# A change to a kernel

A Trainium2 kernel in raw Bass. Each change is traced through the code before it is run; then its result is given, and at the end why.

## The inputs

The reference program's inputs, by name, type and shape:

~~~text
L0_attn_a_x: float32 [16, 1024, 256]
L0_attn_a_W_in: float32 [256, 1024]
L0_attn_a_conv_w: float32 [512, 1, 4]
L0_attn_a_W_x: float32 [512, 32]
L0_attn_a_W_dt: float32 [16, 512]
L0_attn_a_b_dt: float32 [512]
L0_attn_a_W_Bp: float32 [16, 512]
L0_attn_a_D_param: float32 [512]
L0_attn_a_W_out: float32 [512, 256]
L0_attn_b_W_attn: float32 [256, 768]
L0_attn_b_b_attn: float32 [768]
L0_attn_b_W_proj: float32 [256, 256]
L0_attn_b_b_proj: float32 [256]
L0_ffn_weight: float32 [256, 256]
L0_ffn_bias: float32 [256]
~~~

## The kernel

This version passes the check below. Parts that the changes do not touch are left out, as marked.

~~~python
from contextlib import ExitStack
import concourse.bass as bass
import numpy as np
from concourse import mybir
F32 = mybir.dt.float32
BF16 = mybir.dt.bfloat16
FP8 = mybir.dt.float8e4
I32 = mybir.dt.int32
ALU = mybir.AluOpType
ACT = mybir.ActivationFunctionType
AX = mybir.AxisListType
P = 128
BANK = 512
T, D = 1024, 256
NT = T // P
NHALF = T // BANK
TPH = NT // NHALF
KC = D // P
DI, DS, TAPS = 512, 16, 4
NC = DI // P
NH, HS = 16, 16
GH = 4
# ... lines 23 to 37 left out
LN = NT + LN_SMALL + NT
QZ = 6
NU = NT // 2
SCAN_STEPS = {"early": ("ub0", "ub1", "cap"), "late": ("clip", "decay", "scan"), "gate": ("skip", "gate")}
SCAN_LIST = [("early", c) for c in range(NC)] + [(what, c) for c in range(NC) for what in ("late", "gate")]
SCAN_AT = {what: n + 1 for n, what in enumerate((what, c) for when, c in SCAN_LIST
                                                for what in SCAN_STEPS[when])}
MAX_UNITS = [(j, qt, seg) for j in range(GH) for qt in range(NT) for seg in range(qt // TPH + 1)]
NMU = len(MAX_UNITS)
MAX_STEPS = NMU + 4
SETS = [(half, kb) for half in range(NHALF) for kb in range(TPH * (half + 1))]
NSET = len(SETS)
HALF_END = [max(i for i, v in enumerate(SETS) if v[0] == h) for h in range(NHALF)]
MAX_SETS = (0, 10), (0, 10), (0, 10), (6, 12)
PROBS = 8
E_BANK = (0, 1, 2)
W_BANK = 3
M_BANK = (4, 5)
# ... lines 56 to 62 stand in the diff
    "qk_proj": 8, "qk_read": 16, "qk_rest": 8, "qk_mid": 4, "v_proj": NU, "v_ready": NU,
    "max_scores": NG * (NMU + 1), "max_steps": NG * MAX_STEPS, "max_rows": NG * 32,
    "scores": NG * NSET * GH, "probs": NG * NSET * GH, "weighted": NG * NSET, "heads_read": NG * NHALF,
    "heads_turned": NT, "normalised": 2 * NT, "y_turned": NT, "y_ready": NT,
}
for _r in range(4):
    STEPS |= {f"ln{_r}": LN, f"turned{_r}": NU, f"feature_major{_r}": NU,
              f"branch{_r}": NU, f"residual{_r}": NU, f"bias_added{_r}": 1}
    if _r % 2:
        STEPS[f"quant{_r}"] = NHALF * QZ
STEPS["branch2"] = STEPS["residual2"] = NT
for _n in range(4):
    STEPS[f"parts_out{_n}"] = 48
    STEPS[f"stack_in{_n}"] = 16 * 2 * SLOTS
def at(name, seq, k):
    return seq * STEPS[name] + CREDIT + k
def plan(*entries):
    slots = {}
    for first, per, stage, indices in entries:
        for n, index in enumerate(indices):
            slots.setdefault(first + n // per, []).append((stage, index))
# ... lines 84 to 113 stand in the diff
    n_seq = x.shape[0]
    parts_dram = nc.dram_tensor("parts_dram", (n_seq, 4, 3, P, T), BF16, kind="Internal").ap()
    with ExitStack() as ctx:
        def sb(name, shape, dt=F32):
            return ctx.enter_context(nc.sbuf_tensor(name, shape, dt))
        sem = {n: ctx.enter_context(nc.semaphore(n)) for n in STEPS}
        weights_loaded = ctx.enter_context(nc.semaphore("weights_loaded"))
        consts_made = ctx.enter_context(nc.semaphore("consts_made"))
        rounded = ctx.enter_context(nc.semaphore("rounded"))
# ... lines 123 to 125 left out
        w_x_sb = sb("w_x_sb", [P, NC, 2 * DS])
        w_state = sb("w_state", [P, 2, DI])
        w_out_sb = sb("w_out_sb", [P, NC, D])
# ... lines 129 to 131 left out
        conv_sb = sb("conv_sb", [P, NC, TAPS])
        b_dt_sb = sb("b_dt_sb", [P, NC])
        d_sb = sb("d_sb", [P, NC])
# ... lines 135 to 143 left out
        x_in = sb("x_in", [P, NT, D])
        x_mid = sb("x_mid", [P, NT, D])
        x_att = sb("x_att", [P, NT, D])
        norm = sb("norm", [P, 2 * NT * D])
        xn = norm[:, 0:NT * D].rearrange("p (t d) -> p t d", t=NT)
        xn_t = norm[:, NT * D:].rearrange("p (k t) -> p k t", k=KC)
# ... lines 150 to 152 left out
        x_q = sb("x_q", [P, NT, D], FP8)
        stats = sb("stats", [P, NT, 6])
        small = sb("small", [P, 8, NT])
        qs = sb("qs", [P, 3, NT * NB])
        xc_pad = sb("xc_pad", [P, 2, TAPS - 1 + T])
        state_sb = xc_pad[:, 0, TAPS - 1:]
        work = sb("work", [P, 12 * T])
        u_sb = work[:, 0:4 * T].rearrange("p (c t) -> p c t", c=NC)
        z_sb = work[:, 4 * T:8 * T].rearrange("p (c t) -> p c t", c=NC)
# ... lines 162 to 167 stand in the diff
        stacks = [sb("q_stack", [P, 2 * GH, T], BF16), sb("k_stack", [P, 2 * GH, T], BF16)]
        q_stack, k_stack = stacks
        v_aug = sb("v_aug", [P, NT, NH, HS + 1])
        m_part = sb("m_part", [P, 2, GH, NT])
        m_all = sb("m_all", [P, GH * NT])
        m_split = sb("m_split", [P, 4, GH * NT], BF16)
        m_rows = sb("m_rows", [2 * GH * NT, P], BF16)
        rec = sb("rec", [P, 2, NH])
        ps = ctx.enter_context(nc.psum_tensor("ps", [P, 8, BANK], F32))
        x_view = x.rearrange("s (t p) d -> s p t d", p=P)
# ... lines 178 to 195 left out
        with nc.Block() as block:
            @block.sync
            def _(sp):
                sp.wait_ge(prep, 1)
                for dst, src in loads:
                    sp.dma_start(dst, src, allow_slow_non_contiguous=True).then_inc(weights_loaded, 16)
                for name in STEPS:
                    sp.sem_inc(sem[name], CREDIT)
                sp.wait_ge(weights_loaded, 16 * len(loads))
            @block.gpsimd
            def _(pool):
# ... lines 207 to 224 left out
            def _(dve):
# ... lines 226 to 257 left out
                done(nc.vector.tensor_copy(w_ffn_t[:], ps[:, 0, :].rearrange("p (k o) -> p k o", k=KC)))
                assert last == LAST_PREP
            @block.tensor
            def _(pe):
                pe.wait_ge(consts_made, 2)
                pe.wait_ge(prep, LAST_PREP)
                for k in range(KC):
                    for o in range(KC):
                        last = nc.tensor.transpose(ps[:, 0, k * D + o * P:k * D + (o + 1) * P],
# ... lines 267 to 288 stand in the diff
                                                       ("qk_rest", 2 * n + 2))):
                            sp.wait_ge(sem[name], at(name, s, k))
                            sp.dma_start(parts_dram[s, n, m], part[:, m, n % 2, :]
                                         ).then_inc(sem[f"parts_out{n}"], 16)
                def stack(s, g, reused=True):
                    if reused:
                        sp.wait_ge(sem["scores"], at("scores", s, (g - 1) * NSET * GH))
                    for qk in range(2):
                        n = g // 2 * 2 + qk
                        sp.wait_ge(sem[f"parts_out{n}"], at(f"parts_out{n}", s, 48))
                        for slot in range(SLOTS):
                            which = ((0, 0, 0, 1, 1, 2), (0, 1, 2, 0, 1, 0))[qk][slot]
                            rows = parts_dram[s, n, which, g % 2 * GH * HS:(g % 2 + 1) * GH * HS, :]
                            sp.dma_start(
                                stacks[qk][slot * HS:(slot + 1) * HS, g % 2 * GH:(g % 2 + 1) * GH, :],
                                rows.rearrange("(h d) t -> d h t", d=HS)).then_inc(sem[f"stack_in{g}"], 16)
                def rows(s, g):
                    sp.wait_ge(sem["max_steps"], at("max_steps", s, (g + 1) * MAX_STEPS))
                    for m in range(2):
                        sp.dma_start(q_stack[STACK + m:STACK + m + 1, g % 2 * GH:(g % 2 + 1) * GH, :],
                                     m_rows[m * GH * NT:(m + 1) * GH * NT, :]).then_inc(sem["max_rows"], 16)
# ... lines 310 to 350 stand in the diff
                        for k in range(KC):
                            for a in range(2):
                                last = nc.tensor.transpose(
                                    ps[:, F_BANK[u % 2], (2 * k + a) * P:(2 * k + a + 1) * P],
                                    xn[:, 2 * u + a, k * P:(k + 1) * P], ident[:])
                        last.then_inc(sem[f"turned{r}"], 1)
                    return unit
                def project(u, weight, half):
# ... lines 359 to 367 left out
                            last = nc.tensor.matmul(ps[:, F_BANK[u % 2], a * D:(a + 1) * D],
                                                    lhs[:, k, t * P:(t + 1) * P], weight[:, k, :],
                                                    start=k == 0, stop=k == chunks - 1)
                    return last
                def in_proj(s, u):
                    if u == 0:
                        pe.wait_ge(sem["feature_major0"], at("feature_major0", s, NU))
                    if u >= 2:
# ... lines 376 to 383 stand in the diff
                            last = nc.tensor.matmul(ps[32 * j:32 * j + 2 * DS, F_BANK[0], 0:T // 4],
                                                    w_x_sb[:, c, :], u_sb[:, c, j * T // 4:(j + 1) * T // 4],
                                                    start=c == 0, stop=c == NC - 1)
                    last.then_inc(sem["state_proj"], 1)
                def state_out(s, v):
                    c, half = divmod(v, 2)
                    if v == 0:
                        pe.wait_ge(sem["state_ready"], at("state_ready", s, 4))
# ... lines 392 to 395 left out
                    for which, name in ((0, "dt_proj"), (1, "b_proj")):
                        nc.tensor.matmul(ps[:, F_BANK[which], :], w_state[:, which, c * P:(c + 1) * P],
                                         state_sb[:, half * BANK:(half + 1) * BANK],
                                         start=True, stop=True).then_inc(sem[name], 1)
                def out_proj(s, u):
                    if u == 0:
                        pe.wait_ge(sem["scan"], at("scan", s, len(SCAN_AT)))
                    if u >= 2:
                        pe.wait_ge(sem["residual0"], at("residual0", s, u - 1))
                    tile_pair(u, u_sb, w_out_sb, NC).then_inc(sem["branch0"], 1)
                def ffn(r):
                    def unit(s, u):
                        if u == 0:
                            pe.wait_ge(sem[f"feature_major{r}"], at(f"feature_major{r}", s, NU))
# ... lines 410 to 413 left out
                def qk(s, u):
                    n, half = divmod(u, 2)
                    if u == 0:
                        pe.wait_ge(sem["feature_major2"], at("feature_major2", s, NU))
                    if u >= 2:
                        pe.wait_ge(sem["qk_read"], at("qk_read", s, 2 * (u - 1)))
                    col = (n % 2) * D + (n // 2) * P
                    project(u, w_attn_sb[:, :, col:col + P], half).then_inc(sem["qk_proj"], 1)
                def values(s):
                    for u in range(NU):
                        if u == 0:
                            pe.wait_ge(sem["qk_read"], at("qk_read", s, 16))
# ... lines 426 to 433 stand in the diff
                    h, u = g % 2 * GH + j, g * (NMU + 1) + i
                    pe.wait_ge(sem["max_steps"], at("max_steps", s, max_step_of(u - 2)))
                    lo, hi = seg * BANK, min((seg + 1) * BANK, (qt + 1) * P)
                    diagonal = hi == (qt + 1) * P
                    bank = M_BANK[u % 2]
                    last = nc.tensor.matmul(ps[:, bank, 0:hi - lo],
                                            q_stack[0:STACK, h, qt * P:(qt + 1) * P],
                                            k_stack[0:STACK, h, lo:hi], start=True, stop=not diagonal)
# ... lines 442 to 456 left out
                def score(s, g, i, j):
                    half, kb = SETS[i]
                    e = (g * NSET + i) * GH + j
# ... lines 460 to 470 left out
                def weigh(s, g, i):
                    half, kb = SETS[i]
                    e = (g * NSET + i) * GH
                    q0 = max(kb * P, half * BANK) - half * BANK
                    pe.wait_ge(sem["probs"], at("probs", s, e + GH))
                    if kb == 0:
                        pe.wait_ge(sem["heads_read"], at("heads_read", s, g * NHALF + half))
                        if i == 0 and g == 0:
                            pe.wait_ge(sem["v_ready"], at("v_ready", s, NU))
# ... lines 480 to 485 left out
                def heads_out(s):
                    for t in range(NT + 2):
                        if t < NT:
# ... lines 489 to 496 left out
                        if 0 <= t - 1 < NT:
# ... lines 498 to 503 left out
                                                           y_norm[:, v % 2, k * P:(k + 1) * P], ident[:])
                            last.then_inc(sem["y_turned"], 1)
                        if t - 2 >= 0:
                            v = t - 2
                            pe.wait_ge(sem["y_ready"], at("y_ready", s, v + 1))
                            if v >= 2:
                                pe.wait_ge(sem["residual2"], at("residual2", s, v - 1))
                            for k in range(KC):
# ... lines 512 to 518 stand in the diff
                            if i == 0:
                                pe.wait_ge(sem["max_rows"], at("max_rows", s, 32 * (g + 1)))
                            work = [(score, s, g, i, j) for j in range(GH)]
                            if i == MAX_SETS[g][1] and (g + 1 < NG or front):
# ... lines 523 to 529 stand in the diff
                                if g + 1 < NG or front:
                                    max_group(*nxt, *max_share(g, i, m, len(work)))
                            for fn, *args in behind:
                                fn(*args)
                    weigh(s, NG - 1, NSET - 1)
                    if front:
# ... lines 536 to 552 stand in the diff
                    def unit(s, u):
                        act.wait_ge(sem[f"turned{r}"], at(f"turned{r}", s, u + 1))
                        nc.scalar.activation(xn_t[:, :, 2 * u * P:2 * (u + 1) * P],
                                             ps[:, F_BANK[u % 2], :].rearrange("p (k t) -> p k t", k=KC),
                                             ACT.Identity).then_inc(sem[f"feature_major{r}"], 1)
                    return unit
                def in_proj_read(s, u):
                    c, half = divmod(u, 2)
                    act.wait_ge(sem["in_proj"], at("in_proj", s, u + 1))
                    if c < NC:
                        act.wait_ge(sem["conv"], at("conv", s, (c - 1) * TAPS))
                        dst = xc_pad[:, c % 2, TAPS - 1 + half * BANK:TAPS - 1 + (half + 1) * BANK]
                    else:
                        dst = z_sb[:, c - NC, half * BANK:(half + 1) * BANK]
                    nc.scalar.activation(dst, ps[:, F_BANK[u % 2], :],
                                         ACT.Identity if c < NC else ACT.Silu).then_inc(sem["in_proj_read"], 1)
                def silu_u(s, c):
                    act.wait_ge(sem["conv"], at("conv", s, (c + 1) * TAPS))
                    nc.scalar.activation(u_sb[:, c, :], u_sb[:, c, :], ACT.Silu).then_inc(sem["u_ready"], 1)
                def exp_dt(s, v):
# ... lines 573 to 576 left out
                def log_dt(s, c):
# ... lines 578 to 587 left out
                    for dst in (rest[:, n % 2, cols], part[:, 0, n % 2, cols]):
                        nc.scalar.activation(dst, ps[:, F_BANK[u % 2], :], ACT.Identity,
                                             bias=b_qk[:, bias:bias + 1],
                                             scale=1.0 if n % 2 else HS ** -0.5).then_inc(sem["qk_read"], 1)
                fns = {f"feature_major{r}": feature_major(r) for r in range(4)} | {
                    "in_proj_read": in_proj_read, "silu_u": silu_u,
                    "exp_dt": exp_dt, "log_dt": log_dt, "qk_read": qk_read}
                def read_heads(s, g, half):
# ... lines 596 to 602 stand in the diff
                            w = (half + 1) * BANK - max(kb * P, half * BANK)
                            for j in range(GH):
                                e = (g * NSET + i) * GH + j
                                act.wait_ge(sem["scores"], at("scores", s, e + 1))
                                act.wait_ge(sem["weighted"], at("weighted", s, e // GH - 1))
                                nc.scalar.activation(prob[:, e % PROBS, 0:w], ps[:, E_BANK[e % 3], 0:w],
                                                     ACT.Exp).then_inc(sem["probs"], 1)
                            if i - 1 == HALF_END[0]:
# ... lines 611 to 617 stand in the diff
                    for t in range(NT):
                        act.wait_ge(sem["y_turned"], at("y_turned", s, t + 1))
                        if t >= 2:
                            act.wait_ge(sem["branch2"], at("branch2", s, t - 1))
# ... lines 622 to 633 stand in the diff
                    pool.wait_ge(sem[f"ln{r}"], at(f"ln{r}", s, LN))
                    if r == 2:
                        pool.wait_ge(sem["residual2"], at("residual2", s, 0))
                    nc.gpsimd.tensor_tensor(dst[:], src[:], bias[:].unsqueeze(1).to_broadcast([P, NT, D]),
                                            ALU.add).then_inc(sem[f"bias_added{r}"], 1)
                def front_pieces(s):
                    add_bias(s, 1, x_in, x_in, b_ffn_bc)
                    for n in range(4):
                        pool.wait_ge(sem["qk_read"], at("qk_read", s, 4 * n + 4))
                        nc.gpsimd.tensor_tensor(rest[:, n % 2, :], rest[:, n % 2, :], part[:, 0, n % 2, :],
                                                ALU.subtract).then_inc(sem["qk_rest"], 1)
                        pool.wait_ge(sem["qk_mid"], at("qk_mid", s, n + 1))
                        nc.gpsimd.tensor_tensor(part[:, 2, n % 2, :], rest[:, n % 2, :], part[:, 1, n % 2, :],
                                                ALU.subtract).then_inc(sem["qk_rest"], 1)
                    add_bias(s, 2, x_mid, x_in, b_proj_bc)
                front_pieces(0)
                front_pieces(1)
                with pool.Fori(1, n_seq - 1) as s:
                    add_bias(s - 1, 3, x_att, x_att, b_ffn_bc)
                    front_pieces(s + 1)
                add_bias(n_seq - 2, 3, x_att, x_att, b_ffn_bc)
                add_bias(n_seq - 1, 3, x_att, x_att, b_ffn_bc)
# ... lines 656 to 662 stand in the diff
                        dve.wait_ge(sem[f"ln{r}"], at(f"ln{r}", s, k))
# ... lines 664 to 670 stand in the diff
                    return piece
                def rsqrt_of(r):
                    def piece(s, _):
                        m0, v0, m1, v1 = (stats[:, :, i] for i in (1, 2, 4, 5))
                        k = [NT]
                        def step(inst, wait=True):
                            k[0] += 1
                            ln_step(s, r, k[0], inst, wait)
                        step(nc.vector.tensor_tensor(mean, m0, m1, ALU.add), wait=False)
# ... lines 680 to 686 left out
                        step(nc.vector.tensor_scalar(y.bitcast(I32), y.bitcast(I32), -1.0, float(RSQRT_SEED),
                                                     ALU.mult, ALU.add))
                        for _n in range(NEWTON):
                            step(nc.vector.tensor_tensor(a, y, y, ALU.mult))
                            step(nc.vector.scalar_tensor_tensor(a, a, -0.5, var, ALU.mult, ALU.mult))
                            step(nc.vector.scalar_tensor_tensor(y, a, 1.5, y, ALU.add, ALU.mult))
                        step(nc.vector.tensor_scalar(mean, mean, 0.5, None, ALU.mult))
                        assert k[0] == NT + LN_SMALL
                    return piece
# ... lines 696 to 702 stand in the diff
                                                            y[:, t:t + 1], ALU.subtract, ALU.mult),
                                    wait=t == NT - 1)
                    return piece
                def quant_of(r):
                    def piece(s, half):
                        k = [half * QZ]
                        def step(inst, wait=True):
                            k[0] += 1
                            inst.then_inc(sem[f"quant{r}"], 1)
# ... lines 712 to 719 left out
                        step(nc.vector.tensor_reduce(sc, v, axis=AX.X, op=ALU.max, apply_absolute_value=True))
                        step(nc.vector.tensor_scalar(sc, sc, 1.0 / FP6_MAX, SCALE_MIN, ALU.mult, ALU.max))
                        step(nc.vector.reciprocal(rc, sc))
                        step(nc.vector.tensor_scalar(sd, sc, DENORM, None, ALU.mult), wait=False)
                        step(nc.vector.scalar_tensor_tensor(q, v, 1.0 / DENORM, rc.unsqueeze(2).to_broadcast(wide),
                                                            ALU.mult, ALU.mult, saturate=False))
                        dve.sem_inc(rounded, 1)
                        step(nc.vector.tensor_tensor(v, q, sd.unsqueeze(2).to_broadcast(wide), ALU.mult),
                             wait=False)
# ... lines 729 to 735 stand in the diff
                        nc.vector.tensor_tensor(x[:, 2 * u:2 * u + 2, :], x[:, 2 * u:2 * u + 2, :],
                                                ps[:, F_BANK[u % 2], :].rearrange("p (a d) -> p a d", a=2),
                                                ALU.add).then_inc(sem[f"residual{r}"], 1)
                        if u == NU - 1:
                            dve.wait_ge(sem[f"residual{r}"], at(f"residual{r}", s, NU))
                    return piece
                def conv(s, n):
                    c, second = divmod(n, 2)
                    if not second:
                        dve.wait_ge(sem["in_proj_read"], at("in_proj_read", s, 2 * c + 2))
                        nc.vector.tensor_scalar(u_sb[:, c, :], xc_pad[:, c % 2, 0:T], conv_sb[:, c, 0:1], None,
                                                ALU.mult).then_inc(sem["conv"], 1)
                    for j in (2, 3) if second else (1,):
                        dve.wait_ge(sem["conv"], at("conv", s, c * TAPS + j))
                        nc.vector.scalar_tensor_tensor(u_sb[:, c, :], xc_pad[:, c % 2, j:j + T],
                                                       conv_sb[:, c, j:j + 1], u_sb[:, c, :],
                                                       ALU.mult, ALU.add).then_inc(sem["conv"], 1)
                def state_ready(s, _):
                    dve.wait_ge(sem["state_proj"], at("state_proj", s, 1))
                    for j in range(4):
                        nc.vector.tensor_copy(state_sb[0:2 * DS, j * T // 4:(j + 1) * T // 4],
                                              ps[32 * j:32 * j + 2 * DS, F_BANK[0], 0:T // 4]
                                              ).then_inc(sem["state_ready"], 1)
                def early(s, c):
# ... lines 760 to 767 left out
                def late(s, c):
# ... lines 769 to 775 left out
                def gate(s, c):
                    ub, u = ub_sb[c], u_sb[:, c, :]
                    dve.wait_ge(sem["scan"], at("scan", s, SCAN_AT["scan", c]))
                    nc.vector.scalar_tensor_tensor(ub, u, d_sb[:, c:c + 1], ub,
                                                   ALU.mult, ALU.add).then_inc(sem["scan"], 1)
                    dve.wait_ge(sem["scan"], at("scan", s, SCAN_AT["skip", c]))
                    if c == 0:
                        dve.wait_ge(sem["in_proj_read"], at("in_proj_read", s, 4 * NC))
                    nc.vector.tensor_tensor(u, ub, z_sb[:, c, :], ALU.mult).then_inc(sem["scan"], 1)
# ... lines 785 to 791 stand in the diff
                def values(s):
                    dve.wait_ge(sem["weighted"], at("weighted", s, 0))
                    for u in range(NU):
                        dve.wait_ge(sem["v_proj"], at("v_proj", s, u + 1))
                        for b in range(2):
                            inst = nc.vector.tensor_tensor(
                                v_aug[:, 2 * u + b, :, 0:HS],
                                ps[:, F_BANK[u % 2], b * D:(b + 1) * D].rearrange("p (h d) -> p h d", d=HS),
                                b_v_bc[:].rearrange("p (h d) -> p h d", d=HS), ALU.add)
                        inst.then_inc(sem["v_ready"], 1)
# ... lines 802 to 821 left out
                def max_out(s, g):
# ... lines 823 to 825 left out
                    nc.vector.tensor_copy(m_rows[:], ps[0:2 * GH * NT, M_BANK[u % 2], 0:P // 2].bitcast(BF16)
                                          ).then_inc(sem["max_steps"], 1)
                def heads_out(s):
                    dve.wait_ge(sem["bias_added2"], at("bias_added2", s, 1))
                    dve.wait_ge(sem["x_stored"], at("x_stored", s, 0))
                    for t in range(NT + 2):
                        if t < NT:
# ... lines 833 to 836 left out
                            if t >= 2:
                                dve.wait_ge(sem["y_turned"], at("y_turned", s, t - 1))
                            nc.vector.tensor_tensor(y_norm[:, t % 2, :].rearrange("p (h d) -> p h d", d=HS),
                                                    heads[:, :, 0:HS],
                                                    rec[:, t % 2, :].unsqueeze(2).to_broadcast([P, NH, HS]),
                                                    ALU.mult).then_inc(sem["normalised"], 1)
                        if t >= 2:
                            v = t - 2
                            dve.wait_ge(sem["branch2"], at("branch2", s, v + 1))
# ... lines 846 to 856 stand in the diff
                                if g + 1 < NG or front:
                                    max_units(*nxt, *max_share(g, i, m, len(work) + 1))
                                if m < len(work):
                                    fn, *args = work[m]
                                    fn(*args)
                            for fn, *args in behind:
                                fn(*args)
                            if i == MAX_SETS[g][1] - 1 and (g + 1 < NG or front):
                                max_split(*nxt)
                    if front:
                        if MAX_SETS[-1][1] == NSET:
# ... lines 868 to 883 stand in the diff
    return tuple(NMU * k // ((last - first) * parts) for k in ends)
def max_step_of(u):
    g, i = divmod(u, NMU + 1)
    return g * MAX_STEPS + (i + 1 if i < NMU else MAX_STEPS)
_INPUTS = ["L0_attn_a_x", "L0_attn_a_W_in", "L0_attn_a_conv_w", "L0_attn_a_W_x", "L0_attn_a_W_dt",
           "L0_attn_a_b_dt", "L0_attn_a_W_Bp", "L0_attn_a_D_param", "L0_attn_a_W_out",
           "L0_attn_b_W_attn", "L0_attn_b_b_attn", "L0_attn_b_W_proj", "L0_attn_b_b_proj",
           "L0_ffn_weight", "L0_ffn_bias"]
def kernel(**inputs):
# ... lines 893 to 895 left out
    arrays, args = {}, []
    for name in _INPUTS:
        a = np.ascontiguousarray(inputs[name])
        arrays[f"in_{name}"] = a
        args.append(nc.dram_tensor(f"in_{name}", a.shape, mybir.dt.from_np(a.dtype), kind="ExternalInput").ap())
    shape = inputs["L0_attn_a_x"].shape
    args.append(nc.dram_tensor("out", shape, F32, kind="ExternalOutput").ap())
    build_program(nc, *args)
    return run_bass_kernel_spmd(nc, [arrays], core_ids=[0]).results[0]["out"]
~~~

## The check

Each version is built for the chip and then run in the instruction-level simulator with its race detector on. The run must end, and the outputs must be finite and agree with the reference within bounds. A version can fail by a data race, a semaphore race, a deadlock, NaN or inf, wrong values, a read of memory that it has not written, or a refusal by the build. The simulator fills memory that was never written with NaN and refuses most reads of bytes that still belong to an earlier tile. The race detector takes semaphore waits and drains, with what follows from them, as order. Queue order serves between TensorE's matmuls and transposes, except in the row-tile case below; on another engine it does not order a compute instruction's write after an earlier compute instruction's read, whatever the distance. It also counts as data races, when nothing orders them, two engines on one PSUM bank and 32-partition quadrant, reads included; two matmuls from different row tiles of one tiling mode into one bank and quadrant; and two Pool instructions in which different Q7 cores both read or both write the same 16 partitions, the cores being counted from each operand's start partition. A wait on an engine's compute instruction covers its earlier compute instructions. Most reads of SBUF or PSUM bytes last written under another tensor's name are refused, padding included.

## Change 1, to the kernel above

~~~diff
--- before.py
+++ after.py
@@ -56,7 +56,7 @@
 Y_BANK = (2, 3)
 F_BANK = (6, 7)
 STEPS = {
-    "x_loaded": 16, "x_stored": 16,
+    "x_loaded": 16, "x_ahead_loaded": 16, "x_stored": 16,
     "in_proj": 4 * NC, "in_proj_read": 4 * NC, "conv": NC * TAPS, "u_ready": NC,
     "state_proj": 1, "state_ready": 4,
     "dt_proj": 2 * NC, "b_proj": 2 * NC, "dt_exp": 2 * NC, "dt_log": NC, "scan": len(SCAN_AT),
@@ -84,30 +84,31 @@
     return slots
 NSLOT = NG * NSET
 PE_PLAN = plan(
-    (4, 2, "turn3", range(NU)), (6, 2, "ffn3", range(NU)),
-    (8, 2, "turn0", range(NU)), (10, 3, "in_proj", range(2 * NC)),
-    (15, 8, "in_proj", range(2 * NC, 4 * NC)), (17, 1, "state_in", [0]),
-    (18, 2, "state_out", range(8)),
-    (27, 2, "out_proj", range(NU)),
-    (32, 2, "turn1", range(NU)), (34, 2, "ffn1", range(NU)),
+    (0, 2, "turn0", range(NU)), (2, 3, "in_proj", range(2 * NC)),
+    (6, 8, "in_proj", range(2 * NC, 4 * NC)), (7, 1, "in_proj_end", [0]),
+    (9, 2, "turn3", range(NU)), (11, 2, "ffn3", range(NU)), (15, 1, "state_in", [0]),
+    (16, 2, "state_out", range(8)),
+    (25, 2, "out_proj", range(NU)),
+    (31, 2, "turn1", range(NU)), (34, 2, "ffn1", range(NU)),
     (37, 2, "turn2", range(NU)), (39, 3, "qk", range(8)))
 ACT_PLAN = plan(
-    (4, 2, "feature_major3", range(NU)),
-    (8, 2, "feature_major0", range(NU)), (10, 3, "in_proj_read", range(2 * NC)),
-    (15, 8, "in_proj_read", range(2 * NC, 4 * NC)), (15, 4, "silu_u", range(NC)),
-    (18, 2, "exp_dt", range(8)), (22, 2, "log_dt", range(NC)),
-    (32, 2, "feature_major1", range(NU)), (37, 2, "feature_major2", range(NU)),
+    (0, 2, "feature_major0", range(NU)), (2, 3, "in_proj_read", range(2 * NC)),
+    (6, 8, "in_proj_read", range(2 * NC, 4 * NC)), (8, 4, "silu_u", range(NC)),
+    (9, 2, "feature_major3", range(NU)),
+    (16, 2, "exp_dt", range(8)), (20, 2, "log_dt", range(NC)),
+    (31, 2, "feature_major1", range(NU)), (37, 2, "feature_major2", range(NU)),
     (39, 3, "qk_read", range(8)))
 DVE_PLAN = plan(
-    (0, 1, "stats3", [0]), (1, 1, "rsqrt3", [0]), (1, 2, "apply3", range(2)), (2, 1, "quant3", range(2)),
-    (4, 1, "stats0", [0]), (5, 1, "rsqrt0", [0]), (6, 2, "add3", range(NU)), (7, 2, "apply0", range(2)),
-    (11, 2, "conv", range(2 * NC)), (17, 1, "state_ready", [0]),
-    (18, 1, "early", range(NC)), (23, 1, "late", range(NC)), (23, 1, "gate", range(NC)),
-    (27, 2, "add0", range(NU)), (29, 1, "stats1", [0]), (29, 1, "rsqrt1", [0]), (29, 2, "apply1", range(2)),
-    (30, 1, "quant1", range(2)),
+    (0, 1, "stats3", [0]), (1, 1, "rsqrt3", [0]), (2, 1, "xn_free", [0]), (2, 2, "apply3", range(2)),
+    (3, 2, "conv", range(2 * NC)), (7, 1, "quant3", range(2)), (12, 2, "add3", range(NU)),
+    (15, 1, "state_ready", [0]),
+    (16, 1, "early", range(NC)), (21, 1, "late", range(NC)), (21, 1, "gate", range(NC)),
+    (25, 2, "add0", range(NU)), (27, 1, "stats1", [0]), (28, 1, "rsqrt1", [0]), (28, 2, "apply1", range(2)),
+    (29, 1, "quant1", range(2)),
     (34, 2, "add1", range(NU)), (36, 1, "stats2", [0]), (36, 1, "rsqrt2", [0]), (36, 2, "apply2", range(2)),
-    (39, 1, "qk_mid", range(4)))
+    (39, 1, "qk_mid", range(4)), (42, 1, "stats0", [0]), (43, 1, "rsqrt0", [0]), (43, 2, "apply0", range(2)))
 BACK = ("stats3", "rsqrt3", "apply3", "quant3", "turn3", "feature_major3", "ffn3", "add3")
+AHEAD = ("stats0", "rsqrt0", "apply0")
 BEHIND = ("state_out", "add3", "state_ready", "early", "add0", "add1", "qk_mid")
 def build_program(nc, x, w_in, conv_w, w_x, w_dt, b_dt, w_bp, d_param, w_out,
                   w_attn, b_attn, w_proj, b_proj, w_ffn, b_ffn, out):
@@ -162,6 +163,7 @@
         dt_sb = [work[:, (8 + c) * T:(9 + c) * T] for c in range(2)] + [norm[:, c * T:(c + 1) * T] for c in range(2)]
         ub_sb = [work[:, (10 + c) * T:(11 + c) * T] for c in range(2)] + [norm[:, (2 + c) * T:(3 + c) * T]
                                                                           for c in range(2)]
+        x_ahead = work[:, 0:2 * T].rearrange("p (t d) -> p t d", t=NT)
         rest = work[:, 4 * T:6 * T].rearrange("p (c t) -> p c t", c=2)
         part = work[:, 6 * T:9 * T].bitcast(BF16).rearrange("p (s c t) -> p s c t", s=3, c=2)
         heads_sb = sb("heads_sb", [P, NG, T])
@@ -267,22 +269,26 @@
                                                    xn[:, KC + o, k * P:(k + 1) * P], ident[:])
                 last.then_inc(prep_pe, 1)
         with nc.Block() as block:
-            def pieces(table, slot, fns, s, back, front):
-                found = [(stage, fns[stage], s - 1 if stage in BACK else s + 1, i)
-                         for stage, i in table.get(slot, ()) if (back if stage in BACK else front)]
-                return [f[1:] for f in found if f[0] not in BEHIND], [f[1:] for f in found if f[0] in BEHIND]
-            def alone(table, fns, s, back, front):
+            def pieces(table, slot, fns, s, back, front, ahead):
+                due = [(stage, s - 1, i) if stage in BACK else (stage, s + 2, i) if stage in AHEAD else (stage, s + 1, i)
+                       for stage, i in table.get(slot, ())
+                       if (back if stage in BACK else ahead if stage in AHEAD else front)]
+                return [[(fns[stage], seq, i) for stage, seq, i in due if (stage in BEHIND) == behind]
+                        for behind in (False, True)]
+            def alone(table, fns, s, *kinds):
                 for slot in range(NSLOT):
-                    found = [(fns[stage], s - 1 if stage in BACK else s + 1, i)
-                             for stage, i in table.get(slot, ()) if (back if stage in BACK else front)]
-                    for fn, *args in found:
-                        fn(*args)
+                    for which in pieces(table, slot, fns, s, *kinds):
+                        for fn, *args in which:
+                            fn(*args)
             @block.sync
             def _(sp):
                 def load_x(s):
                     sp.wait_ge(sem["bias_added2"], at("bias_added2", s, 0))
                     sp.wait_ge(sem["ln2"], at("ln2", s, 0))
                     sp.dma_start(x_in[:], x_view[s]).then_inc(sem["x_loaded"], 16)
+                def load_ahead(s):
+                    sp.wait_ge(sem["residual0"], at("residual0", s - 1, NU))
+                    sp.dma_start(x_ahead, x_view[s]).then_inc(sem["x_ahead_loaded"], 16)
                 def parts(s, some):
                     for n in some:
                         for m, (name, k) in enumerate((("qk_read", 4 * n + 4), ("qk_mid", n + 1),
@@ -310,41 +316,46 @@
                 def store(s):
                     sp.wait_ge(sem["residual3"], at("residual3", s, NU))
                     sp.dma_start(out_view[s], x_att[:]).then_inc(sem["x_stored"], 16)
-                def body(s, back=True, front=True):
+                def body(s, back=True, front=True, ahead=True):
                     stack(s, 1)
                     if front:
                         load_x(s + 1)
-                    if back:
-                        store(s - 1)
                     rows(s, 1)
                     stack(s, 2)
                     rows(s, 2)
+                    if back:
+                        store(s - 1)
                     stack(s, 3)
+                    if ahead:
+                        load_ahead(s + 2)
                     rows(s, 3)
                     if front:
                         parts(s + 1, (0, 1))
                         stack(s + 1, 0)
                         parts(s + 1, (2, 3))
                         rows(s + 1, 0)
+                load_ahead(0)
                 load_x(0)
+                load_ahead(1)
                 parts(0, range(4))
                 stack(0, 0, reused=False)
                 rows(0, 0)
                 body(0, back=False)
-                with sp.Fori(1, n_seq - 1) as s:
+                with sp.Fori(1, n_seq - 2) as s:
                     body(s)
-                body(n_seq - 1, front=False)
+                body(n_seq - 2, ahead=False)
+                body(n_seq - 1, front=False, ahead=False)
                 store(n_seq - 1)
                 sp.wait_ge(sem["x_stored"], CREDIT + 16 * n_seq)
             @block.tensor
             def _(pe):
                 def turn(r):
                     def unit(s, u):
+                        if r == 0 and u == 0:
+                            pe.wait_ge(sem["residual2"], at("residual2", s - 2, NT))
                         if r % 2:
                             pe.wait_ge(sem[f"quant{r}"], at(f"quant{r}", s, (u // 2 + 1) * QZ))
                         else:
-                            if r == 0 and u == 0:
-                                pe.wait_ge(sem["residual3"], at("residual3", s - 2, NU))
                             pe.wait_ge(sem[f"ln{r}"], at(f"ln{r}", s, NT + LN_SMALL + 2 * u + 2))
                         if u >= 2:
                             pe.wait_ge(sem[f"feature_major{r}"], at(f"feature_major{r}", s, u - 1))
@@ -376,8 +387,10 @@
                         pe.wait_ge(sem["in_proj_read"], at("in_proj_read", s, u - 1))
                     c, half = divmod(u, 2)
                     project(u, w_in_sb[:, :, c * P:(c + 1) * P], half).then_inc(sem["in_proj"], 1)
+                def in_proj_end(s, _):
+                    pe.wait_ge(sem["in_proj_read"], at("in_proj_read", s, 4 * NC))
                 def state_in(s, _):
-                    pe.wait_ge(sem["in_proj_read"], at("in_proj_read", s, 4 * NC))
+                    pe.wait_ge(sem["residual3"], at("residual3", s - 2, NU))
                     pe.wait_ge(sem["u_ready"], at("u_ready", s, NC))
                     for c in range(NC):
                         for j in range(4):
@@ -426,8 +439,9 @@
                         if u >= 2:
                             pe.wait_ge(sem["v_ready"], at("v_ready", s, u - 1))
                         tile_pair(u, xn_t, w_attn_sb[:, :, 2 * D:3 * D], KC).then_inc(sem["v_proj"], 1)
+                    pe.wait_ge(sem["v_ready"], at("v_ready", s, NU))
                 fns = {f"turn{r}": turn(r) for r in range(4)} | {"ffn1": ffn(1), "ffn3": ffn(3)} | {
-                    "in_proj": in_proj, "state_in": state_in, "state_out": state_out,
+                    "in_proj": in_proj, "in_proj_end": in_proj_end, "state_in": state_in, "state_out": state_out,
                     "out_proj": out_proj, "qk": qk}
                 def max_unit(s, g, i):
                     j, qt, seg = MAX_UNITS[i]
@@ -512,7 +526,7 @@
                                 last = nc.tensor.matmul(ps[:, F_BANK[v % 2], 0:D], y_t[:, v % 2, k, :],
                                                         w_proj_sb[:, k, :], start=k == 0, stop=k == KC - 1)
                             last.then_inc(sem["branch2"], 1)
-                def body(s, back=True, front=True):
+                def body(s, back=True, front=True, ahead=True):
                     for g in range(NG):
                         nxt = (s, g + 1) if g + 1 < NG else (s + 1, 0)
                         for i in range(NSET):
@@ -523,7 +537,7 @@
                                 work.append((max_turn, *nxt))
                             if g or i:
                                 work.append((weigh, s, *divmod(g * NSET + i - 1, NSET)))
-                            spread, behind = pieces(PE_PLAN, g * NSET + i, fns, s, back, front)
+                            spread, behind = pieces(PE_PLAN, g * NSET + i, fns, s, back, front, ahead)
                             work += spread
                             for m, (fn, *args) in enumerate(work):
                                 fn(*args)
@@ -536,17 +550,17 @@
                         if MAX_SETS[-1][1] == NSET:
                             max_turn(s + 1, 0)
                         values(s + 1)
-                        pe.wait_ge(sem["v_ready"], at("v_ready", s + 1, NU))
                     heads_out(s)
-                alone(PE_PLAN, fns, -1, False, True)
+                alone(PE_PLAN, fns, -1, False, True, False)
                 max_group(0, 0, 0, NMU)
                 max_turn(0, 0)
                 values(0)
                 body(0, back=False)
-                with pe.Fori(1, n_seq - 1) as s:
+                with pe.Fori(1, n_seq - 2) as s:
                     body(s)
-                body(n_seq - 1, front=False)
-                alone(PE_PLAN, fns, n_seq, True, False)
+                body(n_seq - 2, ahead=False)
+                body(n_seq - 1, front=False, ahead=False)
+                alone(PE_PLAN, fns, n_seq, True, False, False)
             @block.scalar
             def _(act):
                 def feature_major(r):
@@ -596,7 +610,7 @@
                     act.wait_ge(sem["weighted"], at("weighted", s, g * NSET + HALF_END[half] + 1))
                     nc.scalar.activation(heads_sb[:, g, half * BANK:(half + 1) * BANK], ps[:, W_BANK, :],
                                          ACT.Identity).then_inc(sem["heads_read"], 1)
-                def body(s, back=True, front=True):
+                def body(s, back=True, front=True, ahead=True):
                     for g in range(NG):
                         for i in range(NSET):
                             half, kb = SETS[i]
@@ -611,7 +625,7 @@
                                 read_heads(s, g, 0)
                             if i == 0 and g:
                                 read_heads(s, g - 1, 1)
-                            spread, behind = pieces(ACT_PLAN, g * NSET + i, fns, s, back, front)
+                            spread, behind = pieces(ACT_PLAN, g * NSET + i, fns, s, back, front, ahead)
                             for fn, *args in spread + behind:
                                 fn(*args)
                     read_heads(s, NG - 1, 1)
@@ -622,12 +636,13 @@
                         nc.scalar.activation(y_t[:, t % 2, :, :],
                                              ps[:, Y_BANK[t % 2], 0:D].rearrange("p (k t) -> p k t", k=KC),
                                              ACT.Identity).then_inc(sem["y_ready"], 1)
-                alone(ACT_PLAN, fns, -1, False, True)
+                alone(ACT_PLAN, fns, -1, False, True, False)
                 body(0, back=False)
-                with act.Fori(1, n_seq - 1) as s:
+                with act.Fori(1, n_seq - 2) as s:
                     body(s)
-                body(n_seq - 1, front=False)
-                alone(ACT_PLAN, fns, n_seq, True, False)
+                body(n_seq - 2, ahead=False)
+                body(n_seq - 1, front=False, ahead=False)
+                alone(ACT_PLAN, fns, n_seq, True, False, False)
             @block.gpsimd
             def _(pool):
                 def add_bias(s, r, dst, src, bias):
@@ -656,7 +671,7 @@
             @block.vector
             def _(dve):
                 mean, dev, var, y, a = (small[:, i, :] for i in range(5))
-                source = (x_in, x_in, x_in, x_att)
+                source = (x_ahead, x_in, x_in, x_att)
                 def ln_step(s, r, k, inst, wait=True):
                     inst.then_inc(sem[f"ln{r}"], 1)
                     if wait:
@@ -664,7 +679,7 @@
                 def stats_of(r):
                     def piece(s, _):
                         if r == 0:
-                            dve.wait_ge(sem["x_loaded"], at("x_loaded", s, 16))
+                            dve.wait_ge(sem["x_ahead_loaded"], at("x_ahead_loaded", s, 16))
                         for t in range(NT):
                             ln_step(s, r, t + 1, nc.vector.bn_stats(stats[:, t, :], source[r][:, t, :]),
                                     wait=t == NT - 1)
@@ -696,7 +711,7 @@
                 def apply_of(r):
                     def piece(s, half):
                         if r == 0 and half == 0:
-                            dve.wait_ge(sem["turned3"], at("turned3", s - 2, NU))
+                            dve.wait_ge(sem["turned2"], at("turned2", s - 1, NU))
                         for t in range(half * TPH, (half + 1) * TPH):
                             ln_step(s, r, LN,
                                     nc.vector.tensor_scalar(xn[:, t, :], source[r][:, t, :], mean[:, t:t + 1],
@@ -729,7 +744,9 @@
                     return piece
                 def add_of(r):
                     def piece(s, u):
-                        x = source[r]
+                        x = x_att if r == 3 else x_in
+                        if u == 0 and r == 0:
+                            dve.wait_ge(sem["x_loaded"], at("x_loaded", s, 16))
                         if u == 0 and r % 2:
                             dve.wait_ge(sem[f"bias_added{r}"], at(f"bias_added{r}", s, 1))
                         dve.wait_ge(sem[f"branch{r}"], at(f"branch{r}", s, u + 1))
@@ -785,7 +802,9 @@
                 def qk_mid(s, n):
                     dve.wait_ge(sem["qk_rest"], at("qk_rest", s, 2 * n + 1))
                     nc.vector.tensor_copy(part[:, 1, n % 2, :], rest[:, n % 2, :]).then_inc(sem["qk_mid"], 1)
-                fns = {"conv": conv, "state_ready": state_ready, "early": early, "late": late, "gate": gate, "qk_mid": qk_mid}
+                def xn_free(s, _):
+                    dve.wait_ge(sem["turned0"], at("turned0", s, NU))
+                fns = {"xn_free": xn_free, "conv": conv, "state_ready": state_ready, "early": early, "late": late, "gate": gate, "qk_mid": qk_mid}
                 for r in range(4):
                     fns |= {f"stats{r}": stats_of(r), f"rsqrt{r}": rsqrt_of(r), f"apply{r}": apply_of(r), f"add{r}": add_of(r),
                             f"quant{r}": quant_of(r)}
@@ -846,11 +865,11 @@
                             nc.vector.tensor_tensor(x_att[:, v, :], x_mid[:, v, :], ps[:, F_BANK[v % 2], 0:D],
                                                     ALU.add).then_inc(sem["residual2"], 1)
                     dve.wait_ge(sem["residual2"], at("residual2", s, NT))
-                def body(s, back=True, front=True):
+                def body(s, back=True, front=True, ahead=True):
                     for g in range(NG):
                         nxt = (s, g + 1) if g + 1 < NG else (s + 1, 0)
                         for i in range(NSET):
-                            work, behind = pieces(DVE_PLAN, g * NSET + i, fns, s, back, front)
+                            work, behind = pieces(DVE_PLAN, g * NSET + i, fns, s, back, front, ahead)
                             if i == MAX_SETS[g][1] and (g + 1 < NG or front):
                                 work.insert(0, (max_out, *nxt))
                             for m in range(len(work) + 1):
@@ -868,16 +887,19 @@
                             max_out(s + 1, 0)
                         values(s + 1)
                     heads_out(s)
-                alone(DVE_PLAN, fns, -1, False, True)
+                alone(DVE_PLAN, fns, -2, False, False, True)
+                alone(DVE_PLAN, fns, -1, False, True, False)
+                alone(DVE_PLAN, fns, -1, False, False, True)
                 max_units(0, 0, 0, NMU)
                 max_split(0, 0)
                 max_out(0, 0)
                 values(0)
                 body(0, back=False)
-                with dve.Fori(1, n_seq - 1) as s:
+                with dve.Fori(1, n_seq - 2) as s:
                     body(s)
-                body(n_seq - 1, front=False)
-                alone(DVE_PLAN, fns, n_seq, True, False)
+                body(n_seq - 2, ahead=False)
+                body(n_seq - 1, front=False, ahead=False)
+                alone(DVE_PLAN, fns, n_seq, True, False, False)
 def max_share(g, i, m, parts):
     first, last = MAX_SETS[g]
     ends = [min(max((i - first) * parts + k, 0), (last - first) * parts) for k in (m, m + 1)]
~~~

### Trace

1. Hunks in order.
- STEPS: adds the semaphore `x_ahead_loaded`, 16 per sequence.
- Plans: turn0 moves to slot 0, in_proj to slots 2-4 and 6, back work to 9-13, state work to 15-19. stats0/rsqrt0/apply0 move to 42-43 for sequence s+2 (`AHEAD`).
- `x_ahead`: a view of `work` 0:2T.
- `pieces`/`alone`: a third kind, `ahead`.
- SP: `load_ahead`; the store moves behind `rows(s, 2)`; the loop ends at n_seq-2, with an extra peeled body.
- PE: turn0 waits on residual2; `in_proj_end` is new; `state_in` waits on residual3; the v_ready wait moves into `values`.
- ACT: loop bounds and plan.
- DVE: r=0 statistics read `x_ahead`; apply0 waits on turned2; add0 waits on x_loaded; `xn_free` is new; prologue and epilogue change.

2. Prologue counts. `load_ahead(0)` waits for residual0 at(-1, 4) = -4 + CREDIT + 4 = CREDIT, met by the first block's `sem_inc`. DVE runs `alone(-2, ahead)`: stats0, rsqrt0 and apply0 for sequence 0. Then come the front pieces for sequence 0, then `alone(-1, ..., True)` for sequence 1. `load_ahead(1)` waits for residual0 at(0, 4), which DVE's front pass gives before it asks for x_ahead_loaded at(1, 16). SP issues `load_x(0)` before that wait, so add0's x_loaded can be met. No cycle. turn0 for sequence 0 waits at CREDIT - 8; CREDIT is in a left-out line.

3. Does `x_ahead` collide with `u_sb`? It covers u_sb rows c=0,1. The DMA for s+2 follows residual0(s+1, NU). Those adds waited on branch0, so out_proj's reads of u_sb are over. The next writer is conv(s+2, c=0) in slot 3 of the next body. It comes behind `xn_free`, which waits for turned0; turn0 waited for ln0 up to LN, so apply0's reads are done. `if u == 0 and r == 0: dve.wait_ge(sem["x_loaded"]...)` restores the wait that stats0 formerly gave x_in. Both buffers are ordered.

4. Is xn safe in slots 43 to 2? apply0(b+2) waits for turned2(b+1, NU), so the last transpose reading xn is finished. values(b+1) reads only xn_t (norm 2T:4T), apart from xn (0:2T). In the next body, feature_major0 overwrites xn_t after turned0. Its transposes follow `values` on PE, and a wait on a PE instruction covers the earlier matmuls. apply3 stands behind `xn_free` and its wait on turned0. Closed; y_norm's declaration is not printed.

5. F_BANK 6 and 7. turn0(b+1) waits for residual2(b-1, NT), so DVE's reads of the branch2 banks are over. In body 0 the moved `pe.wait_ge(sem["v_ready"], at("v_ready", s, NU))` covers values(0). in_proj u=0 waits for feature_major0 NU. `in_proj_end` in slot 7 waits for all 16 reads before turn3 in slot 9. state_in waits for residual3(b-1, NU), after ffn3's adds in slots 12-13. The banks are ordered.

6. Can the new slots deadlock? ACT in slot 3 takes u=3,4,5; u=4 (c=2) waits for conv 4, which DVE's slot 3 gives. u=6 (c=3) waits for conv 8, DVE's slot 4. PE u=8 in slot 6 waits for seven reads, ACT's slot 4. DVE's conv c=0 needs reads 1 and 2, issued in ACT's slot 2. Each need points to an equal or earlier slot. No cycle appears.

7. What else lives under z? `z_sb` is work 4T:8T; `rest` is 4T:6T; `part` is 6T:9T as bf16. One part row of T bf16 values is T/2 fp32 columns, so part[0] is 6T:7T, part[1] is 7T:8T and part[2] is 8T:9T. z index 2 (in_proj u=12,13) therefore overwrites part[:, 0], and z index 3 (u=14,15) overwrites part[:, 1]. These writes for sequence b+1 moved from slot 15 to slot 6 of body b. Who read part last? The DMAs `sp.dma_start(parts_dram[s, n, m], part[:, m, n % 2, :])` for n=2,3 of sequence b, issued at the end of body b-1 (or in the prologue), with completion on parts_out2 and parts_out3.

8. Which wait orders those DMA reads before ACT's write? `in_proj_read` is printed whole: for c >= NC it waits only for in_proj. PE's in_proj waits for feature_major0 and in_proj_read. The waits on parts_out2/3 are in `stack`, with `n = g // 2 * 2 + qk`: g=0 and g=1 wait for parts_out0/1 only, g=2 is the first to wait for 2/3. SP issues `stack(s, 2)` after `rows(s, 1)`, which waits for max_steps at 2 * MAX_STEPS. With MAX_SETS[0] = (0, 10) those steps end around slot 10. In the old plan, z in slot 15 came after PE had begun group 2's max units in slot 12; their q_stack/k_stack inputs come from stack_in2, though the wait itself is in left-out lines. In slot 6 PE has used only stacks 0 and 1.

9. Could another chain serve? SP waits for qk_rest before issuing the last part DMA, and max_rows(b, 0) follows in SP order, reaching PE at i == 0. That orders Pool's reads and the issue of the part DMAs. It holds no wait on parts_out2/3. The Trainium skill's DMA page says completion is not FIFO per issuing engine and gives the full completion semaphore as the ordering a kernel author has. The later-completing-means-earlier-read guarantee there holds only inside one engine's queue, and the check takes semaphore waits as order. Left-out lines 578-587 may hold qk_read's reuse wait for part, but qk_read runs from slot 39, after this write. Body 0 has the same gap: `parts(0, range(4))`, `stack(0, 0)` and `rows(0, 0)` never wait on parts_out2/3 before z of sequence 1.

10. Other movers of part. dt_sb[0] (work 8T:9T) is part[2]; exp_dt is now in slot 16, after group 2's stack use starts in slot 12, so it stays behind the parts_out2/3 chain. conv writes in slot 3 touch only work 0:4T. The moved store still precedes heads_out's x_stored wait.

11. Weighing. The `x_ahead` reuse, the xn reuse and the banks are closed by their waits. The z write in slot 6 has lost the indirect order that slot 15 had against the DMA reads of part for n=2,3. No printed wait on parts_out2/3 replaces it. In practice the DMAs probably finish long before, so values would likely be right, but a race detector needs only the absence of order. The gap is first met in body 0 with u=12. The forecast is a data race between ACT's z_sb write and the parts DMA reading the same SBUF bytes.

Verdict before the run: it fails with a data race (chance of passing: 13 in 100).

### Result

The version deadlocked.

~~~text
DeadlockException: Deadlock detected!
simulate(): machine quiescent with 23 timeline(s) still parked — deadlock:
  Core 0: DVE waits for PE, PE waits for DVE.
  The program has branches, so an instruction said to be still to come may never run.
  Core 0: DVE is stuck at I-14009 (TensorReduce, kernel.py:827): max_scores (Sem120) is 329 and must be >= 330. PE I-2933 (Matmult, kernel.py:457) adds 1 on each pass of its loop, and PE is stuck in that loop at I-3658; 538 more instructions would add to it.
  Core 0: PE is stuck at I-3658 (Matmult, kernel.py:379): residual3 (Sem154) is 32 and must be >= 33. DVE I-14018 (TensorTensor, kernel.py:753) would add 1, but comes 3 instructions after I-14009, where DVE is stuck; 15 more instructions would add to it.
  Core 0: PL is stuck at I-12235 (TensorTensor, kernel.py:652): ln1 (Sem
~~~

## Trying a fix

DVE waits at `max_scores` for 330, which PE raises; PE's tile matmul waits for `residual3` 33, which DVE raises; the PL line is cut. In slot 12 DVE's work list is empty, so `max_share` gives it 48 // 10 = 4 units before the `BEHIND` piece `add3`. PE has seven pieces there: 4 scores, `weigh`, ffn3 u=2 and 3. Before u=2 it has issued 48 * 5 // 70 = 3 units, hence 329. ffn3 u=2 likely waits in a left-out line for the first add. The change put ffn3 at 11 but add3 at 12; both began at 6 before. The first adds must come in the slot of ffn3 u=0 and 1. Moving add3 to 11 restores that without moving PE's bank order; add0 and add1 already match their producers.

~~~diff
--- before.py
+++ after.py
@@ -101,5 +101,5 @@
 DVE_PLAN = plan(
     (0, 1, "stats3", [0]), (1, 1, "rsqrt3", [0]), (2, 1, "xn_free", [0]), (2, 2, "apply3", range(2)),
-    (3, 2, "conv", range(2 * NC)), (7, 1, "quant3", range(2)), (12, 2, "add3", range(NU)),
+    (3, 2, "conv", range(2 * NC)), (7, 1, "quant3", range(2)), (11, 2, "add3", range(NU)),
     (15, 1, "state_ready", [0]),
     (16, 1, "early", range(NC)), (21, 1, "late", range(NC)), (21, 1, "gate", range(NC)),
~~~

Adds 0 and 1 now run in slot 11, which has no max units, and need only ffn3 u=0 and 1 from PE's slot 11. PE's slot 12 then finds `residual3` at 34, so u=2 and 3 and the remaining max units proceed. Counts and memory stay as they were. The remaining risk is a later fault in the back half, the moved store or the peeled bodies, or the race over `part` forecast in step 8; stack 1's DMAs follow those reads on the same rings, which likely orders them. Chance of passing: 80 in 100.

The patched version passed the check.

The pass confirms that the wait cycle is gone and that no later fault, the race of step 8 included, is reported; the patched version was not run on a chip. One plan entry moves two slots' worth of adds one slot earlier, adds no wait and keeps every other part of the change. It cures the fault. The try rests on ffn's wait, which stands in left-out lines; the message shows it only as PE's wait for `residual3` at 33. The try's "must come in the slot of ffn3 u=0 and 1" is too strict: the first adds need only stand on DVE before a wait for more max units than PE issues ahead of ffn3 u=2. No other mend was tried.

## Why change 1 failed

Each queue blocks in program order, so a producer and a consumer in one slot are safe only if their order inside the slot agrees with all else waited on there; `pieces`, the two work loops and `max_share` show it. Before the change the first adds, in slot 6, preceded ffn3 u=2, in slot 7. A chip would hang too, by the unsatisfiable waits of the Trainium skill's page on debugging hangs (not run).

The trace in hindsight. Step 6 went wrong. It tested in_proj against conv, then wrote "Each need points to an equal or earlier slot. No cycle appears." ffn3 against add3 was never tested, and an equal slot was taken as safe. Step 5 even placed "ffn3's adds in slots 12-13" without setting them beside ffn3 u=2 in slot 12. ffn's own wait is left out, but two alternating banks in `F_BANK` require one.

Steps 8, 9 and 11 forecast a race between the z write and the DMA reads of `part`. The patched version keeps in_proj in slot 6 and the same `parts` and `stack` lines, yet no race is reported, so the forecast is refuted for the check. Step 9 named the rule that likely decides it, and did not apply it: within one ring a later packet's write comes after an earlier packet's read. SP issues `stack(s, 1)` after those reads, and by their outer dimensions of 128 and 16 both kinds of DMA spread over 16 engines. PE's max units for group 1, ahead of the z write, likely wait for `stack_in1` in a left-out line. With such a wait on a later DMA in the same rings, a wait for the earlier DMA's own completion is not needed for a write after its read. The same rule would serve on a chip, if that wait is there (not run).

To carry over. When a change moves stages between slots of interleaved in-order queues, recheck every pair of stages on different queues in which one waits for the other, a wait for a free bank or buffer included. A pair in the same slot needs its order inside the slot worked out, with `BEHIND` placement and the shares of other waited-on work counted on both engines.
